# A change to a kernel

A Trainium2 kernel in Tile for eight cores. Each change is traced through the code before it is run; then its result is given, and at the end why.

## The inputs

From the reference program:

~~~python
kernel_name = 'mk_conv_preact_d2_conv_nhwc512_r2_6c1608'
~~~

The reference program's inputs, by name, type and shape, before any split over the cores:

~~~text
x: bfloat16 [8, 32, 32, 256]
L0_conv_qkv_w: bfloat16 [768, 256]
L0_conv_qkv_b: bfloat16 [768]
L0_conv_bias_table: bfloat16 [225, 16]
L1_conv_W: bfloat16 [256, 256]
L1_conv_b: bfloat16 [256]
~~~

## The kernel

This version passes the check below.

~~~python
import numpy as np
import ml_dtypes
from concourse import mybir
import concourse.bass as bass
from concourse.masks import make_identity
from concourse.replica_groups import get_cc_xor_peer_info
ALU = mybir.AluOpType
ACT = mybir.ActivationFunctionType
BF = mybir.dt.bfloat16
F32 = mybir.dt.float32
GROUP = [list(range(8))]
def input_shard_spec():
    return {"x": (None, "hbm", ("core_a", "core_b"), None)}
def _consts():
    sel = np.zeros((128, 128), np.float32)
    for j in range(64):
        for w in range(2):
            sel[(7 - j // 8) * 15 + 7 - j % 8, w * 64 + j] = 1.0
    gm = np.kron(np.eye(16), np.full((8, 8), 1.0 / 8192.0)).astype(np.float32)
    half = (np.arange(128) % 32 < 16).astype(np.float32)
    f = np.zeros((128, 132), np.float32)
    f[:, :128] = gm
    f[:, 128] = half
    f[:, 129] = 1.0 - half
    f[:, 130] = 1e-5
    mask = np.zeros((8, 128, 64), np.float32)
    for core in range(8):
        for w in range(2):
            wr, wc = 2 * (core % 2) + w, core // 2
            reg = np.zeros((8, 8))
            if wr == 3:
                reg[4:, :] += 2
            if wc == 3:
                reg[:, 4:] += 1
            reg = reg.reshape(64)
            mask[core, w * 64:(w + 1) * 64] = -100.0 * (reg[:, None] != reg[None, :])
    return sel.astype(ml_dtypes.bfloat16), f, mask.astype(ml_dtypes.bfloat16)
def kernel(tc, ins, outs):
    nc = tc.nc
    out = outs[0]
    x = ins["x"]
    qkv_w, qkv_b = ins["L0_conv_qkv_w"], ins["L0_conv_qkv_b"]
    btab, lw, lb = ins["L0_conv_bias_table"], ins["L1_conv_W"], ins["L1_conv_b"]
    sel_np, fc_np, mask_np = _consts()
    sel_d = nc.inline_tensor(sel_np, name="c_sel")
    fc_d = nc.inline_tensor(fc_np, name="c_f32")
    mask_d = nc.inline_tensor(mask_np, name="c_mask")
    units = [(t, 1) for t in range(8)]
    db = [nc.dram_tensor(f"db{u}", [n, 32, 32, 256], BF) for u, (_, n) in enumerate(units)]
    pid = nc.sync.partition_id()
    with (
        tc.sbuf_pool(name="const", bufs=1) as cp,
        tc.sbuf_pool(name="work", bufs=2) as wp,
        tc.psum_pool(name="spsum", bufs=1) as sp,
        tc.psum_pool(name="wpsum", bufs=1) as pp,
    ):
        nc.scalar.preload_act_table_set("natural_log_exp_and_others")
        xs = cp.tile([128, 8, 256], BF, name="xs")
        xr = x.rearrange("t r c d -> (r c) t d")
        nc.sync.dma_start(out=xs[:, 0:4, :], in_=xr[:, 0:4, :])
        nc.scalar.dma_start(out=xs[:, 4:8, :], in_=xr[:, 4:8, :])
        ones_t = cp.tile([128, 1], BF, name="ones_t")
        nc.gpsimd.memset(ones_t[:], 1.0)
        onesr = cp.tile([1, 128], BF, name="onesr")
        nc.gpsimd.memset(onesr[:], 1.0)
        ident = cp.tile([128, 128], BF, name="ident")
        make_identity(nc, ident[:])
        vx = [cp.tile([128, 2, 16, 17], BF, name=f"vx{i}") for i in range(2)]
        for v in vx:
            nc.gpsimd.memset(v[:, :, :, 16:17], 1.0)
        wraw = cp.tile([128, 6, 256], BF, name="wraw")
        nc.sync.dma_start(out=wraw[:], in_=qkv_w.rearrange("(a p) c -> p a c", p=128))
        fc = cp.tile([128, 132], F32, name="fc")
        nc.sync.dma_start(out=fc[:], in_=fc_d[:])
        sel = cp.tile([128, 128], BF, name="sel")
        nc.sync.dma_start(out=sel[:], in_=sel_d[:])
        mk = cp.tile([128, 64], BF, name="mk")
        nc.sync.dma_start(out=mk[:], in_=mask_d[bass.ds(pid, 1)].rearrange("a p f -> (a p) f"))
        qb = cp.tile([1, 256], BF, name="qb")
        nc.sync.dma_start(out=qb[:], in_=bass.AP(tensor=qkv_b[:].tensor, offset=0, ap=[[0, 1], [1, 256]]))
        vb = cp.tile([128, 256], BF, name="vb")
        lraw = cp.tile([128, 2, 256], BF, name="lraw")
        lbr = cp.tile([1, 256], BF, name="lbr")
        bg = cp.tile([113, 1024], BF, name="bg")
        gm, m_e, m_o, eps = fc[:, 0:128], fc[:, 128:129], fc[:, 129:130], fc[:, 130:131]
        xv = [cp.tile([128, 2, 256], BF, name=f"xv{p}") for p in range(4)]
        x1 = [cp.tile([128, 2, 256], BF, name=f"x1_{p}") for p in range(4)]
        xT = [cp.tile([128, 8, 128], BF, name=f"xT{h}") for h in range(2)]
        wT = [cp.tile([128, 768], BF, name=f"wT{h}") for h in range(2)]
        lT = cp.tile([128, 2, 256], BF, name="lT")
        bm = cp.tile([128, 4, 4, 64], BF, name="bm")
        rz = cp.tile([128, 8, 16], F32, name="rz")
        qs = cp.tile([128, 2], F32, name="qs")
        qp = cp.tile([1, 256], BF, name="qp")
        gat1 = cp.tile([128, 8, 32], F32, name="gat1")
        gat2 = [cp.tile([128, 8, 8 if p < 3 else 9], F32, name=f"gat2_{p}") for p in range(4)]
        gatf = cp.tile([128, 8, 32], F32, name="gatf")
        gath = cp.tile([128, 8, 2048], BF, name="gath")
        oall = cp.tile([128, 8, 256], BF, name="oall")
        onesf = cp.tile([128, 1], F32, name="onesf")
        nc.gpsimd.memset(onesf[:], 1.0)
        flag = cp.tile([1, 1], mybir.dt.int32, name="flag")
        st = {}
        place = {"q": "X", "av0": "X", "stat1": "X", "st2p": "Y", "av1": "Y", "qsp": "Y", "gs": "W", "v": 0, "fill": "Z", "h": "Z", "x1T": "Z", "ltp": "Z", "bsel0": "Y", "bsel1": "Z"}
        def bank(name, dt=F32, at=None):
            at = place.get(name, "W") if at is None else at
            shape = [128, 512 if dt == F32 else 1024]
            if isinstance(at, int):
                return sp.tile(shape, dt, name=f"{name}_{at}", offset=2048 * at)
            return pp.tile(shape, dt, name=name, tag=at)
        def gs_reduce(key, gat, n):
            s = wp.tile([128, n], F32, name=f"s{n}")
            st["red", key] = nc.vector.tensor_reduce(out=s[:], in_=gat[:].rearrange("p r f -> p f r"), axis=mybir.AxisListType.X, op=ALU.add)
            st["s", key] = s
        def gs_mm(key, n):
            ps = bank("gs", at={"g1": "Y", 2: 1}.get(key))
            nc.tensor.matmul(ps[:, 0:n], lhsT=gm, rhs=st["s", key][:, 0:n], start=True, stop=True)
            st["gs", key] = ps
        def gs_var(key, n):
            n2, ps = n // 2, st["gs", key]
            m = wp.tile([128, n2], F32, name=f"m{n}")
            nc.vector.tensor_copy(m[:], ps[:, 0:n2])
            v = wp.tile([128, n2], F32, name=f"v{n}")
            nc.vector.tensor_tensor(out=v[:], in0=m[:], in1=m[:], op=ALU.mult)
            nc.vector.tensor_tensor(out=v[:], in0=ps[:, n2:n], in1=v[:], op=ALU.subtract)
            st["mv", key] = (m, v)
        def gs_rstd(key, n):
            m, v = st["mv", key]
            r = wp.tile([128, n // 2], F32, name=f"r{n}")
            nc.scalar.activation(out=v[:], in_=v[:], func=ACT.Ln, bias=eps)
            nc.scalar.activation(out=r[:], in_=v[:], func=ACT.Exp, scale=-0.5)
            st["r", key] = r
        def gs_shift(key, n):
            m, _ = st["mv", key]
            b = wp.tile([128, n // 2], F32, name=f"b{n}")
            nc.vector.scalar_tensor_tensor(out=b[:], in0=m[:], scalar=-1.0, in1=st["r", key][:], op0=ALU.mult, op1=ALU.mult)
            st["b", key] = b
        with tc.collective(
            replica_groups=GROUP,
            shared_outs=[d[:] for d in db] + [gat1[:]] + [g[:] for g in gat2],
            sems=13,
        ) as cc, tc.manual_schedule():
            sq = [cp.tile([128, n, 256], BF, name=f"sq{k}") for k, n in enumerate((4, 2, 2))]
            nc.vector.tensor_tensor(out=sq[0][:], in0=xs[:, 0:4, :], in1=xs[:, 0:4, :], op=ALU.mult)
            nc.vector.tensor_tensor(out=sq[1][:], in0=xs[:, 4:6, :], in1=xs[:, 4:6, :], op=ALU.mult)
            nc.scalar.activation(out=sq[2][:], in_=xs[:, 6:8, :], func=ACT.Square)
            stat1_ps = bank("stat1")
            xTp = [sp.tile([128, 1024], BF, name=f"xTp{h}", offset=2048 * h) for h in range(2)]
            wTp = [sp.tile([128, 1024], BF, name=f"wTp{h}", offset=4096 + 2048 * h) for h in range(2)]
            def stat1(s, k, t0, n, off):
                for t in range(t0, t0 + n):
                    for hf in range(2):
                        col = k * 16 + hf * 8 + t
                        nc.tensor.matmul(stat1_ps[:, col:col + 1], lhsT=s[:, t - off, hf * 128:(hf + 1) * 128], rhs=ones_t[:], start=True, stop=True)
            def xtr(hf, ts):
                for t in ts:
                    nc.tensor.transpose(xTp[hf][:, t * 128:(t + 1) * 128], xs[:, t, hf * 128:(hf + 1) * 128], ident[:])
            stat1(xs, 0, 0, 4, 0)
            xtr(0, range(4))
            stat1(sq[0], 1, 0, 4, 0)
            stat1(xs, 0, 4, 4, 0)
            stat1(sq[1], 1, 4, 2, 4)
            stat1(sq[2], 1, 6, 2, 6)
            st1 = cp.tile([128, 32], F32, name="st1")
            nc.vector.tensor_copy(st1[:], stat1_ps[:, 0:32])
            inc = cc.remote_dma_broadcast_einops(gat1[:], st1[:], remote_sem=cc.sems[0], repeat="R p f -> S p R f")
            cc.wait_inc(cc.sems[0], inc, acquire=[gat1[:]])
            bsrc = btab[:, :].tensor
            for lo, n in ((0, 112), (112, 1)):
                nc.gpsimd.dma_start(
                    out=bg[lo:lo + n, :].rearrange("p (a b) -> p a b", a=8),
                    in_=bass.AP(tensor=bsrc, offset=lo * 16, ap=[[16, n], [240, 8], [1, 128]]))
            nc.gpsimd.tensor_copy(qp[:].rearrange("p (tt g e) -> p g tt e", tt=2, g=4), qb[:].rearrange("p (g tt e) -> p g tt e", tt=2, g=4))
            nc.gpsimd.dma_start(out=vb[:], in_=bass.AP(tensor=qkv_b[:].tensor, offset=512, ap=[[0, 128], [1, 256]]))
            nc.gpsimd.dma_start(out=lraw[:], in_=lw.rearrange("(a p) c -> p a c", p=128))
            nc.gpsimd.dma_start(out=lbr[:], in_=bass.AP(tensor=lb[:].tensor, offset=0, ap=[[0, 1], [1, 256]]))
            def fill(n, at=None):
                ps = bank("fill", at=at)
                for _ in range(n):
                    nc.tensor.matmul(ps[:], lhsT=ident[:], rhs=xs[:, 0:2, :].rearrange("p a b -> p (a b)"), start=True, stop=True)
            def wtr(hf):
                for a in range(6):
                    c0 = (a // 2) * 256
                    if a < 4:
                        dst = wTp[hf][:, c0:c0 + 256].rearrange("p (tt g e) -> p g tt e", tt=2, g=4)[:, 2 * (a % 2):2 * (a % 2) + 2]
                        idn = ident[:].rearrange("p (g tt e) -> p g tt e", g=2, tt=2)
                    else:
                        dst = wTp[hf][:, a * 128:(a + 1) * 128]
                        idn = ident[:]
                    nc.tensor.transpose(dst, wraw[:, a, hf * 128:(hf + 1) * 128], idn)
            xtr(0, range(4, 8))
            nc.scalar.copy(xT[0][:], xTp[0][:].rearrange("p (t k) -> p t k", t=8))
            xtr(1, range(8))
            wtr(0)
            gs_reduce("g1", gat1, 32)
            gs_mm("g1", 32)
            nc.vector.tensor_copy(xT[1][:], xTp[1][:].rearrange("p (t k) -> p t k", t=8))
            nc.scalar.copy(wT[0][:, 256:768], wTp[0][:, 256:768])
            wtr(1)
            gs_var("g1", 32)
            gs_rstd("g1", 32)
            for hf in range(2):
                nc.vector.tensor_scalar(out=wT[hf][:, 0:256], in0=wTp[hf][:, 0:256], scalar1=0.25, scalar2=None, op0=ALU.mult)
            nc.scalar.copy(wT[1][:, 256:768], wTp[1][:, 256:768])
            gs_shift("g1", 32)
            r1, b1 = st["r", "g1"], st["b", "g1"]
            fill(3)
            def xn_stage(p, engs):
                xn = cp.tile([128, 2, 256], BF, name=f"xn{p}")
                st[p, "xn"] = xn
                for k, (hf, im) in enumerate(((0, 0), (1, 0), (0, 1), (1, 1))):
                    c = hf * 8 + 2 * p + im
                    o, i = xn[:, hf, im * 128:(im + 1) * 128], xT[hf][:, 2 * p + im, :]
                    if engs[k] == "A":
                        nc.scalar.activation(out=o, in_=i, func=ACT.Identity, scale=r1[:, c:c + 1], bias=b1[:, c:c + 1])
                    else:
                        e = nc.gpsimd if engs[k] == "P" else nc.vector
                        e.tensor_scalar(out=o, in0=i, scalar1=r1[:, c:c + 1], scalar2=b1[:, c:c + 1], op0=ALU.mult, op1=ALU.add)
            def proj(p, names="kq"):
                xn = st[p, "xn"]
                for nm in names:
                    base = 256 if nm == "k" else 0
                    dst = bank(nm)
                    st[p, nm + "ps"] = dst
                    for tt in range(2):
                        for hf in range(2):
                            w = wT[hf][:, base + tt * 128:base + (tt + 1) * 128]
                            nc.tensor.matmul(dst[:, tt * 256:(tt + 1) * 256], lhsT=w, rhs=xn[:, hf, :], start=(hf == 0), stop=(hf == 1))
            def proj_v(p, at=None):
                xn = st[p, "xn"]
                psv = bank("v", at=at)
                st[p, "vps"] = psv
                for im in range(2):
                    for hf in range(2):
                        nc.tensor.matmul(psv[:, im * 256:(im + 1) * 256], lhsT=xn[:, hf, im * 128:(im + 1) * 128], rhs=wT[hf][:, 512:768], start=(hf == 0), stop=(hf == 1))
            def evac_k(p):
                keo = wp.tile([128, 2, 512], BF, name="keo")
                st[p, "keo"] = keo
                for eo, m in enumerate((m_e, m_o)):
                    nc.scalar.activation(out=keo[:, eo, :], in_=st[p, "kps"][:], func=ACT.Copy, scale=m)
            def evac_q(p):
                q = wp.tile([128, 2, 256], BF, name="q")
                st[p, "q"] = q
                nc.vector.tensor_tensor(out=q[:], in0=st[p, "qps"][:].rearrange("p (a b) -> p a b", a=2), in1=qs[:, :, None].to_broadcast([128, 2, 256]), op=ALU.add)
            def evac_v(p):
                o, i = vx[p % 2][:, :, :, 0:16], st[p, "vps"][:].rearrange("p (a h d) -> p a h d", a=2, h=16)
                if p == 0:
                    nc.scalar.copy(o, i)
                else:
                    nc.vector.tensor_copy(o, i)
            def xv_stage(p):
                nc.gpsimd.tensor_tensor(out=xv[p][:, 0, :], in0=xs[:, 2 * p, :], in1=vb[:], op=ALU.add)
                for w in range(2):
                    nc.gpsimd.tensor_tensor(out=xv[p][(1 - w) * 64:(2 - w) * 64, 1, :], in0=xs[w * 64:(w + 1) * 64, 2 * p + 1, :], in1=vb[w * 64:(w + 1) * 64, :], op=ALU.add)
            def scores(p):
                sb = sp.tile([128, 4, 2, 4, 64], F32, name="sb", offset=0)
                st[p, "sb"] = sb
                keo, q = st[p, "keo"], st[p, "q"]
                for c in range(4):
                    for g in range(4):
                        nc.tensor.matmul(
                            sb[c * 32:(c + 1) * 32, g].rearrange("p a b c -> p a (b c)"), lhsT=ident[g * 32:(g + 1) * 32, g * 32:(g + 1) * 32],
                            rhs=bm[g * 32:(g + 1) * 32, c].rearrange("p h i -> p (h i)")[:, None, :].to_broadcast([32, 2, 256]),
                            start=True, stop=False, skip_group_check=True)
                for im in range(2):
                    for tt in range(2):
                        for eo in range(2):
                            for w in range(2):
                                for g in range(4):
                                    o = tt * 256 + im * 128 + w * 64
                                    nc.tensor.matmul(
                                        sb[w * 64:(w + 1) * 64, g, im, tt * 2 + eo, :],
                                        lhsT=keo[g * 32:(g + 1) * 32, eo, o:o + 64],
                                        rhs=q[g * 32:(g + 1) * 32, tt, im * 128 + w * 64:im * 128 + w * 64 + 64],
                                        start=False, stop=True, skip_group_check=True)
            def expo(p, im):
                at = wp.tile([128, 4, 4, 64], BF, name=f"at{im}")
                st[p, "at", im] = at
                nc.scalar.activation(out=at[:], in_=st[p, "sb"][:, :, im], func=ACT.Exp)
            def av_mm(p):
                for w in range(2):
                    st[p, "av", w] = bank(f"av{w}")
                for h in range(16):
                    for im in range(2):
                        for w in range(2):
                            c = w ^ im
                            nc.tensor.matmul(
                                st[p, "av", w][c * 64:(c + 1) * 64, h * 17:h * 17 + 17],
                                lhsT=st[p, "at", im][w * 64:(w + 1) * 64, h // 4, h % 4, :],
                                rhs=vx[p % 2][w * 64:(w + 1) * 64, im, h, :],
                                start=True, stop=True)
            def norm(p, mid=lambda: None, late=lambda: None):
                ws = range(2)
                a3 = [st[p, "av", w][:, 0:272].rearrange("p (h d) -> p h d", h=16) for w in ws]
                y = [wp.tile([128, 256], BF, name=f"y{w}") for w in ws]
                for w in ws:
                    nc.vector.reciprocal(rz[:, 2 * p + w, :], a3[w][:, :, 16])
                mid()
                for w in ws:
                    nc.vector.tensor_tensor(out=y[w][:].rearrange("p (h d) -> p h d", h=16), in0=a3[w][:, :, 0:16], in1=rz[:, 2 * p + w, :, None].to_broadcast([128, 16, 16]), op=ALU.mult)
                late()
                for im in range(2):
                    for w in ws:
                        c = w ^ im
                        nc.vector.tensor_tensor(out=x1[p][w * 64:(w + 1) * 64, im, :], in0=y[w][c * 64:(c + 1) * 64, :], in1=xv[p][c * 64:(c + 1) * 64, im, :], op=ALU.add)
            def squares(p, eng):
                sq1 = wp.tile([128, 2, 256], BF, name="sq1")
                st[p, "sq1"] = sq1
                eng.tensor_tensor(out=sq1[:], in0=x1[p][:], in1=x1[p][:], op=ALU.mult)
            def stats2(p):
                ps = bank("st2p")
                for k, src in enumerate((x1[p], st[p, "sq1"])):
                    for im in range(2):
                        for hf in range(2):
                            c = k * 4 + hf * 2 + im
                            nc.tensor.matmul(ps[:, c:c + 1], lhsT=src[:, im, hf * 128:(hf + 1) * 128], rhs=ones_t[:], start=True, stop=True)
                st2 = wp.tile([128, 8 if p < 3 else 9], F32, name=f"st2_{p // 3}")
                if p == 3:
                    nc.tensor.matmul(ps[:, 8:9], lhsT=st["ok"][:], rhs=ones_t[:], start=True, stop=True)
                nc.vector.tensor_copy(st2[:], ps[:, 0:8 if p < 3 else 9])
                inc = cc.remote_dma_broadcast_einops(gat2[p][:], st2[:], remote_sem=cc.sems[1 + p], repeat="R p f -> S p R f")
                cc.wait_inc(cc.sems[1 + p], inc, acquire=[gat2[p][:]])
            def rows_ok():
                z = rz[:].rearrange("p t h -> p (t h)")
                ok = [wp.tile([128, 128], BF, name=f"ok{k}") for k in range(2)]
                st["ok"] = ok[0]
                nc.gpsimd.tensor_scalar(out=ok[0][:], in0=z, scalar1=1e20, scalar2=None, op0=ALU.is_le)
                nc.gpsimd.tensor_scalar(out=ok[1][:], in0=z, scalar1=1e-15, scalar2=None, op0=ALU.is_ge)
                nc.gpsimd.tensor_tensor(out=ok[0][:], in0=ok[0][:], in1=ok[1][:], op=ALU.mult)
            def set_flag():
                ps = bank("okp")
                nc.tensor.matmul(ps[0:1, 0:1], lhsT=st["s", 3][:, 8:9], rhs=onesf[:], start=True, stop=True)
                nc.vector.tensor_scalar(out=flag[:], in0=ps[0:1, 0:1], scalar1=131071.5, scalar2=None, op0=ALU.is_lt)
            def x1_tr(p, split=False):
                st[p, "x1n"] = wp.tile([128, 2, 2, 128], BF, name="x1n")
                one = None if split else bank("x1T", BF, at=0 if p == 2 else None)
                for im in range(2):
                    ps = bank("x1T", BF, at=(2, "Z")[im]) if split else one
                    st[p, "x1T", im] = ps
                    for hf in range(2):
                        j = hf * 2 + im
                        nc.tensor.transpose(ps[:, j * 128:(j + 1) * 128], x1[p][:, im, hf * 128:(hf + 1) * 128], ident[:])
            def x1_norm(p, im, engs):
                x1n, r2, b2, x1T = st[p, "x1n"], st["r", p], st["b", p], st[p, "x1T", im]
                for hf in range(2):
                    j = hf * 2 + im
                    o, i = x1n[:, im, hf, :], x1T[:, j * 128:(j + 1) * 128]
                    if engs[hf] == "A":
                        nc.scalar.activation(out=o, in_=i, func=ACT.Identity, scale=r2[:, j:j + 1], bias=b2[:, j:j + 1])
                    else:
                        nc.vector.tensor_scalar(out=o, in0=i, scalar1=r2[:, j:j + 1], scalar2=b2[:, j:j + 1], op0=ALU.mult, op1=ALU.add)
            def linear(p, im, split=False):
                if im == 0 or split:
                    st[p, "hps"] = bank("h", at="XY"[im] if split else {1: 3, 2: 1}.get(p))
                h = st[p, "hps"][:, im * 256:(im + 1) * 256]
                st[p, "h", im] = h
                nc.tensor.matmul(h, lhsT=onesr[:], rhs=lbr[:], start=True, stop=False)
                for hf in range(2):
                    nc.tensor.matmul(h, lhsT=st[p, "x1n"][:, im, hf, :], rhs=lT[:, hf, :], start=False, stop=(hf == 1))
            def send(unit, o):
                t0, n = units[unit]
                for arm in tc.SwitchCoreId(engines=[mybir.EngineType.Pool], n=128):
                    r = arm.logical % 8
                    pe = get_cc_xor_peer_info(arm.logical, r)
                    dst = db[unit][:, (r % 2) * 16:(r % 2) * 16 + 16, (r // 2) * 8:(r // 2) * 8 + 8, :].rearrange("n r c d -> r c n d")
                    cc.remote_dma(dst, o, remote_sem=cc.sems[5 + unit], pid=pe.peer_pid, routing_id=pe.peer_routing_id, dma_engine_mask=pe.peer_dma_mask)
                    if r == 0:
                        k = sum(bin(get_cc_xor_peer_info(arm.logical + k, k).peer_dma_mask).count("1") for k in range(8))
                        cc.wait_inc(cc.sems[5 + unit], k, acquire=[db[unit][:]])
            def store(t, skip=0):
                nc.sync.dma_start(
                    out=out[t].rearrange("h w c -> (h w c)").rearrange("(a b) -> a b", a=64),
                    in_=db[t][0].rearrange("h w c -> (h w c)").rearrange("(a b) -> a b", a=64), cond=(pid + skip == 0))
            def lif(p, im):
                t = 2 * p + im
                h = st[p, "h", im]
                u = wp.tile([128, 256], F32, name=f"u{im}")
                st["u", t] = u
                if t == 0:
                    nc.vector.tensor_copy(u[:], h)
                else:
                    nc.vector.scalar_tensor_tensor(out=u[:], in0=st["v"][:], scalar=0.5, in1=h, op0=ALU.mult, op1=ALU.add)
                if t < 7:
                    v = wp.tile([128, 256], F32, name="vs")
                    nc.vector.scalar_tensor_tensor(out=v[:], in0=u[:], scalar=2.0, in1=u[:], op0=ALU.is_lt, op1=ALU.mult)
                    st["v"] = v
            def spike(p, im, eng, dst=None):
                t = 2 * p + im
                u = st["u", t]
                if dst is not None:
                    nc.vector.scalar_tensor_tensor(out=dst, in0=u[:], scalar=2.0, in1=x1[p][:, im, :], op0=ALU.is_ge, op1=ALU.add)
                    return
                o = wp.tile([128, 256], BF, name=f"o{im}")
                if eng is nc.gpsimd:
                    spk = wp.tile([128, 256], BF, name="spk")
                    eng.tensor_scalar(out=spk[:], in0=u[:], scalar1=2.0, scalar2=None, op0=ALU.is_ge)
                    eng.tensor_tensor(out=o[:], in0=spk[:], in1=x1[p][:, im, :], op=ALU.add)
                else:
                    eng.scalar_tensor_tensor(out=o[:], in0=u[:], scalar=2.0, in1=x1[p][:, im, :], op0=ALU.is_ge, op1=ALU.add)
                send(t, o[:])
            xn_stage(0, "ADDD")
            proj(0, "k")
            ps = bank("qsp")
            for tt in range(2):
                nc.tensor.matmul(ps[:, tt:tt + 1], lhsT=qp[:, tt * 128:(tt + 1) * 128], rhs=onesr[:, 0:1], start=True, stop=True)
            nc.vector.tensor_scalar(out=qs[:], in0=ps[:, 0:2], scalar1=0.25, scalar2=None, op0=ALU.mult)
            proj(0, "q")
            evac_k(0)
            evac_q(0)
            for half in range(2):
                ps = bank(f"bsel{half}")
                for cc_ in range(2):
                    c = half * 2 + cc_
                    for k in range(2):
                        for g in range(4):
                            o = ps[g * 32:(g + 1) * 32, cc_ * 256:(cc_ + 1) * 256]
                            if k == 0:
                                nc.tensor.matmul(o, lhsT=sel[0:113, c * 32:(c + 1) * 32], rhs=bg[:].rearrange("p (i g h) -> p i g h", g=4, h=4)[:, :, g, :], start=True, stop=False, skip_group_check=True)
                            else:
                                nc.tensor.matmul(o, lhsT=ident[:, c * 32:(c + 1) * 32], rhs=mk[:, :, None].to_broadcast([128, 64, 4]), start=False, stop=True, skip_group_check=True)
                o, i = bm[:, half * 2:half * 2 + 2].rearrange("p c h i -> p c i h"), ps[:].rearrange("p (c i h) -> p c i h", c=2, h=4)
                if half == 0:
                    nc.scalar.copy(o, i)
                else:
                    nc.vector.tensor_copy(o, i)
            for p in range(1, 4):
                xn_stage(p, "PPPP")
                xv_stage(p - 1)
            xv_stage(3)
            proj_v(0, at="W")
            evac_v(0)
            for i in range(3):
                a, b = i - 1, i - 2
                scores(i)
                expo(i, 0)
                expo(i, 1)
                proj(i + 1, "k")
                evac_k(i + 1)
                proj(i + 1, "q")
                evac_q(i + 1)
                if i == 0:
                    ltp = bank("ltp", BF)
                    for hf in range(2):
                        for k in range(2):
                            nc.tensor.transpose(ltp[:, hf * 256 + k * 128:hf * 256 + (k + 1) * 128], lraw[:, k, hf * 128:(hf + 1) * 128], ident[:])
                    nc.vector.tensor_copy(lT[:], ltp[:, 0:512].rearrange("p (a b) -> p a b", a=2))
                if i < 2:
                    fill(2, "Y")
                if a >= 0:
                    stats2(a)
                if b >= 0:
                    linear(b, 0)
                    linear(b, 1)
                    lif(b, 0)
                    spike(b, 0, nc.gpsimd)
                proj_v(i + 1)
                av_mm(i)
                if a >= 0:
                    fill(1, 1)
                    gs_reduce(a, gat2[a], 8)
                    gs_mm(a, 8)
                    fill(2, 1)
                evac_v(i + 1)
                if b >= 0:
                    lif(b, 1)
                    spike(b, 1, nc.gpsimd)
                    store(0)
                    store(1)
                def mid():
                    gs_var(a, 8)
                    gs_rstd(a, 8)
                    x1_tr(a)
                def late():
                    gs_shift(a, 8)
                    if a == 0:
                        x1_norm(a, 0, "AA")
                if a >= 0:
                    norm(i, mid, late)
                else:
                    norm(i)
                squares(i, nc.vector)
                if a == 0:
                    x1_norm(a, 1, "DD")
            scores(3)
            expo(3, 0)
            expo(3, 1)
            fill(4, "W")
            stats2(2)
            x1_norm(1, 0, "DD")
            x1_norm(1, 1, "AA")
            linear(1, 0)
            lif(1, 0)
            fill(1, "W")
            av_mm(3)
            spike(1, 0, nc.vector)
            store(2)
            linear(1, 1)
            norm(3)
            rows_ok()
            gs_reduce(2, gat2[2], 8)
            squares(3, nc.vector)
            fill(3, "W")
            gs_mm(2, 8)
            stats2(3)
            x1_tr(2)
            x1_tr(3, split=True)
            gs_var(2, 8)
            gs_rstd(2, 8)
            lif(1, 1)
            gs_shift(2, 8)
            x1_norm(2, 0, "AA")
            x1_norm(2, 1, "AA")
            spike(1, 1, nc.vector)
            store(3)
            fill(2, "W")
            gs_reduce(3, gat2[3], 9)
            gs_mm(3, 8)
            gs_var(3, 8)
            gs_rstd(3, 8)
            linear(2, 0)
            linear(2, 1)
            lif(2, 0)
            gs_shift(3, 8)
            x1_norm(3, 0, "AA")
            linear(3, 0, split=True)
            x1_norm(3, 1, "DD")
            set_flag()
            spike(2, 0, nc.vector)
            linear(3, 1, split=True)
            lif(2, 1)
            spike(2, 1, nc.vector)
            lif(3, 0)
            spike(3, 0, nc.vector)
            lif(3, 1)
            spike(3, 1, nc.vector)
        redo = nc.values_load(flag[0:1, 0:1], min_val=0, max_val=1)
        with tc.If(redo > 0):
            with tc.collective(replica_groups=GROUP, shared_outs=[gatf[:], gath[:]], sems=2) as cc2:
                idf = cp.tile([128, 128], F32, name="idf")
                nc.vector.tensor_copy(idf[:], ident[:])
                def safe_exp(p, im):
                    at = wp.tile([128, 4, 4, 64], BF, name=f"at{im}")
                    st[p, "at", im] = at
                    for c in range(8):
                        g, k = c // 2, 2 * (c % 2)
                        sc = wp.tile([128, 128], F32, name="sc")
                        nc.vector.tensor_copy(sc[:].rearrange("p (h i) -> p h i", h=2), st[p, "sb"][:, g, im, k:k + 2, :])
                        ps = bank("scT")
                        nc.tensor.transpose(ps[:, 0:128], sc[:], idf[:])
                        pw = ps[:, 0:128].rearrange("p (w j) -> p w j", w=2)
                        mx = wp.tile([128, 2], F32, name="mx")
                        nc.vector.tensor_reduce(out=mx[:], in_=pw, axis=mybir.AxisListType.X, op=ALU.max)
                        d = wp.tile([128, 2, 64], F32, name="d")
                        nc.vector.tensor_tensor(out=d[:], in0=pw, in1=mx[:, :, None].to_broadcast([128, 2, 64]), op=ALU.subtract)
                        e = wp.tile([128, 128], BF, name="e")
                        nc.scalar.activation(out=e[:], in_=d[:].rearrange("p w j -> p (w j)"), func=ACT.Exp)
                        pb = bank("eT", BF)
                        nc.tensor.transpose(pb[:, 0:128], e[:], ident[:])
                        nc.vector.tensor_copy(at[:, g, k:k + 2, :], pb[:, 0:128].rearrange("p (h i) -> p h i", h=2))
                stf = cp.tile([128, 32], F32, name="stf")
                for p in range(4):
                    proj(p)
                    proj_v(p)
                    evac_k(p)
                    evac_q(p)
                    evac_v(p)
                    scores(p)
                    for im in range(2):
                        safe_exp(p, im)
                    av_mm(p)
                    norm(p)
                    squares(p, nc.vector)
                    ps = bank("stf")
                    for k, src in enumerate((x1[p], st[p, "sq1"])):
                        for im in range(2):
                            for hf in range(2):
                                c = k * 4 + hf * 2 + im
                                nc.tensor.matmul(ps[:, c:c + 1], lhsT=src[:, im, hf * 128:(hf + 1) * 128], rhs=ones_t[:], start=True, stop=True)
                    nc.vector.tensor_copy(stf[:].rearrange("p (k q j) -> p k q j", k=2, q=4)[:, :, p], ps[:, 0:8].rearrange("p (k j) -> p k j", k=2))
                inc = cc2.remote_dma_broadcast_einops(gatf[:], stf[:], remote_sem=cc2.sems[0], repeat="R p f -> S p R f")
                cc2.wait_inc(cc2.sems[0], inc, acquire=[gatf[:]])
                gs_reduce("f", gatf, 32)
                gs_mm("f", 32)
                gs_var("f", 32)
                gs_rstd("f", 32)
                gs_shift("f", 32)
                for p in range(4):
                    st["r", p] = st["r", "f"][:, p * 4:(p + 1) * 4]
                    st["b", p] = st["b", "f"][:, p * 4:(p + 1) * 4]
                    x1_tr(p)
                    for im in range(2):
                        x1_norm(p, im, "AA")
                    for im in range(2):
                        linear(p, im)
                    for im in range(2):
                        lif(p, im)
                        spike(p, im, nc.vector, dst=oall[:, 2 * p + im, :])
                inc = cc2.remote_dma_broadcast_einops(gath[:], oall[:].rearrange("p t c -> p (t c)"), remote_sem=cc2.sems[1], repeat="R p f -> S p R f")
                cc2.wait_inc(cc2.sems[1], inc, acquire=[gath[:]])
                for t in range(8):
                    for r in range(8):
                        nc.sync.dma_start(
                            out=out[t][(r % 2) * 16:(r % 2) * 16 + 16, (r // 2) * 8:(r // 2) * 8 + 8, :],
                            in_=gath[:, r, t * 256:(t + 1) * 256], cond=(pid == 0))
        for t in range(4, 8):
            store(t, redo)
~~~

## The check

Each version is built for the chip and then run in the instruction-level simulator with its race detector on. The run must end, and the outputs must be finite and agree with the reference within bounds. A version can fail by a data race, a semaphore race, a deadlock, NaN or inf, wrong values, a read of memory that it has not written, or a refusal by the build. The simulator fills memory that was never written with NaN and refuses most reads of bytes that still belong to an earlier tile. Tile gives a tile its slot at its first write; tiles of one tag take their slots in the order in which the code first writes them, while other ready work may be reordered; a deadlock over slots is found when the kernel is built.

## Change 1, to the kernel above

~~~diff
--- before.py
+++ after.py
@@ -351,7 +351,7 @@
                         nc.vector.tensor_scalar(out=o, in0=i, scalar1=r2[:, j:j + 1], scalar2=b2[:, j:j + 1], op0=ALU.mult, op1=ALU.add)
             def linear(p, im, split=False):
                 if im == 0 or split:
-                    st[p, "hps"] = bank("h", at="XY"[im] if split else {1: 3, 2: 1}.get(p))
+                    st[p, "hps"] = bank("h", at={(2, 0): 1, (2, 1): 0, (3, 0): "X", (3, 1): "Y"}[p, im] if split else {1: 3, 2: 1}.get(p))
                 h = st[p, "hps"][:, im * 256:(im + 1) * 256]
                 st[p, "h", im] = h
                 nc.tensor.matmul(h, lhsT=onesr[:], rhs=lbr[:], start=True, stop=False)
@@ -515,16 +515,16 @@
             fill(2, "W")
             gs_reduce(3, gat2[3], 9)
             gs_mm(3, 8)
+            set_flag()
             gs_var(3, 8)
             gs_rstd(3, 8)
-            linear(2, 0)
-            linear(2, 1)
+            linear(2, 0, split=True)
+            linear(2, 1, split=True)
             lif(2, 0)
             gs_shift(3, 8)
             x1_norm(3, 0, "AA")
             linear(3, 0, split=True)
             x1_norm(3, 1, "DD")
-            set_flag()
             spike(2, 0, nc.vector)
             linear(3, 1, split=True)
             lif(2, 1)
~~~

### Trace

1. The diff, hunk by hunk.
   - In `linear`, the split lookup becomes a dict: (2,0) to bank 1, (2,1) to bank 0, (3,0) to "X", (3,1) to "Y". The unsplit lookup is unchanged.
   - `set_flag()` moves up to directly after `gs_mm(3, 8)`, before `gs_var(3, 8)`. It touches tag W (`okp`), `st["s", 3]`, `onesf` and `flag`.
   - `linear(2, 0)` and `linear(2, 1)` gain `split=True`, so `h` for p=2 uses two `sp` tiles, `h_1` and `h_0`.
   - The old `set_flag()` call is removed.

2. Dict keys. The split calls are (2,0), (2,1), (3,0) and (3,1), and all four are present. Pair 3 still gets X and Y. In the redo arm `linear(p, im)` is unsplit, so p=2 still makes one tile at bank 1 and both halves share `st[p, "hps"]`. No key is missing.

3. Does bank 0 still hold live data when `linear(2, 1)` starts? Its previous tile is `x1T_0`, from `x1_tr(2)` with `at=0 if p == 2`. Its readers are `x1_norm(2, 0, "AA")` and `x1_norm(2, 1, "AA")`, both earlier in the code. The matmuls using `x1n` depend on those activations, but the first one, `lhsT=onesr[:], rhs=lbr[:]`, does not. It is, however, the first write of `h_0`, so it waits for release of `x1T_0`, after both reads. The next writer of bank 0 is `scores` in the redo arm. This closes.

4. Bank 1 for `linear(2, 0)`. Its earlier tile is `gs_1` from `gs_mm(2, 8)`, read by `gs_var(2, 8)`, which stands before it. Columns 0:256 of `h_1` are written and read by `lif(2, 0)`. Columns 256:512 of `h_0` are written and read by `lif(2, 1)`. Each half opens with `start=True` and accumulates twice in its own bank. No unwritten column is read.

5. Inputs of the moved `set_flag`. `matmul(ps[0:1, 0:1], lhsT=st["s", 3][:, 8:9], rhs=onesf[:])` reads `s9`, written by `gs_reduce(3, gat2[3], 9)` two calls earlier, while `onesf` was memset at the start. The data exists, and the operands are the same fp32 ones as before.

6. The bank of `okp`. `place.get("okp", "W")` gives W, in `pp` with `bufs=1`, so one slot. For `gs_mm(3, 8)`, `{"g1": "Y", 2: 1}.get(3)` is None and `place["gs"]` is W. Both tiles share that slot, and `gs` is written first.

7. When is `gs` released? Its readers are in `gs_var(3, 8)`: `nc.vector.tensor_copy(m[:], ps[:, 0:n2])` and the subtract with `in0=ps[:, n2:n]`, where n=8 and n2=4. Before the change both stood ahead of `okp`. Now both stand behind `set_flag()`.

8. The new order by engine.
   - PE: the `gs` matmul into W, then the `okp` matmul into W.
   - Vector: `tensor_scalar(out=flag[:], in0=ps[0:1, 0:1], ...)`, then the `gs_var` copy, multiply and subtract.
   - The `okp` matmul needs the W slot, which needs both `gs_var` reads done. Those follow the `flag` instruction on Vector, which needs the `okp` matmul. The Trainium skill's PSUM page states that the VectorE queue is strict FIFO, so the `gs_var` reads cannot pass a stalled `flag` instruction. The cycle is closed.

9. Could the scheduler lift `gs_var` ahead of `flag`? Its reads are ready once `gs` is written, so free reordering would break the cycle. The block, however, is opened under `tc.manual_schedule()`, whose name points to code order being kept. Its exact rule is not printed. The surrounding code behaves accordingly: `gs_var(1, 8)` in `mid()` precedes `fill(4, "W")`, `gs_var(2, 8)` precedes `linear(2, 0)` in bank 1, and the old `set_flag()` followed `gs_var(3, 8)`. Each tile's reads come before the next write of its bank.

10. Remaining places. `spike(2, ...)` and `lif(3, ...)` keep their order, and no semaphore, wait or send changes. `flag` is read after the collective block, so writing it earlier is harmless in itself.

11. Weighing. The split of `linear(2, ...)` closes on its slot order. The moved `set_flag()` asks for the single W slot while `gs` still has readers queued behind an instruction that depends on it. With code order kept, this occurs on every schedule and would be found at build. Only reordering of the Vector work would avert it. The forecast is a deadlock over the W slot.

Verdict before the run: it deadlocks (chance of passing: 8 in 100).

### Result

The version deadlocked.

~~~text
concourse.bass_interp.DeadlockException: Deadlock detected!
Tile okp_1888 (needed by I-1889, InstMatmult from kernel.py::332) is waiting for a slot of tag 'W' of pool 'wpsum' (bufs=1); all of that tag's slots are held by gs_1886.
If the tiles on a line above must be live at the same time, raise bufs= for their tag or give some of them another tag.
Core 0, ins I-1890, InstTensorScalarPtr from kernel.py::333 deadlocked waiting for instruction I-1889, InstMatmult from kernel.py::332 to complete in instruction I-1890
Core 0, ins I-1892, InstTensorCopy from kernel.py::122 deadlocked waiting for instruction I-1890, InstTensorScalarPtr from kernel.py::333 to start in instruction I-1892
Core 0, ins I-1894, InstTensorTensor from kernel.py::124 deadlocked waiting for instruction I-1892, InstTensorCopy from kernel.py::122 to complete in instruction I-1894
Core 0, ins I-1895, InstTensorTensor from kernel.py::125 deadlocked waiting for instruction I-1894, InstTensorTensor from kernel.py::124 to complete in instruction I-1895
Core 0, ins I-1895, InstTensorTensor from kernel.py::125 deadlocked waiting for instruction I-1892, InstTensorCopy from kernel.py::122 to start in instruction I-1895
Core 0, ins I-1897, InstActivation from kernel.py::130 deadlocked waiting for instruction I-1895, InstTensorTensor from kernel.py::125 to complete in instruction I-1897
Core 0, ins I-1898, InstActivation from kernel.py::131 deadlocked waiting for instruction I-1897, InstActivation from kernel.py::130 to complete in instruction I-1898
Core 0, ins I-1900, InstMatmult from kernel.py::357 deadlocked waiting for instruction I-1889, InstMatmult from kernel.py::332 to start in instruction I-1900
Core 0, ins I-1901, InstMatmult from kernel.py::359 deadlocked waiting for instruction I-1900, InstMatmult from kernel.py::357 to start in instruction I-1901
Core 0, ins I-1902, InstMatmult from kernel.py::359 de
~~~

## Trying a fix

Step 8 found this cycle: `okp_1888` (I-1889) needs slot W of `gs_1886`, whose readers I-1892 and I-1895 queue behind the `flag` write I-1890. `okp` needs a bank whose readers stand earlier; Y qualifies and keeps the early `set_flag()`. The message is cut.

~~~diff
--- before.py
+++ after.py
@@ -329,5 +329,5 @@
                 nc.gpsimd.tensor_tensor(out=ok[0][:], in0=ok[0][:], in1=ok[1][:], op=ALU.mult)
             def set_flag():
-                ps = bank("okp")
+                ps = bank("okp", at="Y")
                 nc.tensor.matmul(ps[0:1, 0:1], lhsT=st["s", 3][:, 8:9], rhs=onesf[:], start=True, stop=True)
                 nc.vector.tensor_scalar(out=flag[:], in0=ps[0:1, 0:1], scalar1=131071.5, scalar2=None, op0=ALU.is_lt)
~~~

The last tile in Y is `st2p` of pair 3, and its only reader, the copy into `st2`, precedes `set_flag()` on Vector. The `okp` matmul can then run, `flag` follows, and `gs_var(3, 8)` reads W undisturbed. The next Y tile is `h` of `linear(3, 1, split=True)`, coded after the `flag` read. Tag Y keeps its size. The remaining risk is a fault hidden in the split over banks 1 and 0, whose earlier readers all stand before it. Chance of passing: 93 in 100.

The patched version passed the check.

The run confirms that the patched version passes with `okp` in Y, the early `set_flag()` and the split of `linear(2, ...)` together; it was not run on a chip. The patch cures the fault for the check and gives up no part of the change. It adds two ties, both to reads that are coded earlier: `okp` waits for the copy into `st2` of pair 3, and the Y tile of `linear(3, 1, split=True)` waits for the `flag` instruction's read of `okp`.

## Why change 1 failed

The rule that decides the case comes from the code and the message: tag W of `wpsum` has one slot, and a new tile gets it only after the last read of the old one, which must not stand behind a user of the new tile. In the first kernel `set_flag()` came after `gs_var(3, 8)`, so both reads of `gs` preceded the first write of `okp`.

On a chip. The build stops while the instructions are being ordered, so no program exists and nothing reaches a chip.

The trace in hindsight. Step 8 decided it, on the slot and the two reads that step 7 names.

Step 9 left one doubt, since the rule of `tc.manual_schedule()` "is not printed". The message's wait of the `gs_var` copy for the `flag` instruction "to start" settles it: the Vector order was kept.

Step 8 also leaned on the queue being strict FIFO. The message shows the order already binding when instructions are ordered.

The split of `linear(2, ...)`, closed in steps 2 to 4, stays in the patched version, which passed. One detail of step 3 is false: in the redo arm the next writer of bank 0 is `proj_v(0)`, which runs before `scores(0)` and takes bank 0 through `"v": 0` in `place`. The slot order of `h_0` still closes, because `lif(2, 1)` reads it before the redo arm.

To carry over. When a call that takes a tile of a `bufs=1` tag is moved under `tc.manual_schedule()`, check that no read of that tag's previous tile waits, through its data or through the order on an engine, for the first write of the new tile or for anything that depends on that write. Here the two reads waited through the order on Vector.
